# A change to a kernel

A Trainium2 kernel in raw Bass. Each change is traced through the code before it is run; then its result is given, and at the end why.

## The inputs

From the reference program:

~~~python
kernel_name = 'mk_xattn_ffn_d2_seqx_r8_35ece4'
~~~

The reference program's inputs, by name, type and shape:

~~~text
x: float32 [16, 128, 128]
ctx_1024: float32 [16, 120, 128]
L0_xattn_Wq: float32 [128, 128]
L0_xattn_bq: float32 [128]
L0_xattn_Wk: float32 [128, 128]
L0_xattn_bk: float32 [128]
L0_xattn_Wv: float32 [128, 128]
L0_xattn_bv: float32 [128]
L0_xattn_Wo: float32 [128, 128]
L0_xattn_bo: float32 [128]
L0_xattn_w1: float32 [64, 3]
L0_xattn_b1: float32 [64]
L0_xattn_w2: float32 [64, 64]
L0_xattn_b2: float32 [64]
L0_xattn_w3: float32 [1, 64]
L0_xattn_b3: float32 [1]
L0_ffn_norm_scale: float32 [128]
L0_ffn_w_router: float32 [8, 128]
L0_ffn_w_up: float32 [8, 512, 128]
L0_ffn_w_down: float32 [8, 128, 256]
L1_xattn_Wq: float32 [8, 128, 128]
L1_xattn_bq: float32 [8, 128]
L1_xattn_Wk: float32 [8, 128, 128]
L1_xattn_bk: float32 [8, 128]
L1_xattn_Wv: float32 [8, 128, 128]
L1_xattn_bv: float32 [8, 128]
L1_xattn_Wc: float32 [128, 1024]
L1_xattn_bc: float32 [128]
L1_ffn_router_w: float32 [128, 8]
L1_ffn_router_b: float32 [8]
L1_ffn_W1: float32 [8, 128, 64]
L1_ffn_b1: float32 [8, 64]
L1_ffn_W2: float32 [8, 64, 128]
L1_ffn_b2: float32 [8, 128]
~~~

## The kernel

This version passes the check below. Parts that the changes do not touch are left out, as marked.

~~~python
import math
from contextlib import ExitStack
import numpy as np
import concourse.bass as bass
from concourse import mybir
F32 = mybir.dt.float32
F32R = mybir.dt.float32r
BF16 = mybir.dt.bfloat16
U32 = mybir.dt.uint32
ALU = mybir.AluOpType
ACT = mybir.ActivationFunctionType
AX_X = mybir.AxisListType.X
P = 128
NB, LQ, LK, D = 16, 128, 120, 128
H0, DK0 = 16, 8
DH0 = 64
NE = 8
HID0 = 256
H1, E1 = 8, 128
K1, DILATIONS = 64, (1, 2, 4, 8)
F1 = 64
LOG_T_MIN, LOG_T_MAX = math.log(0.1), math.log(10.0)
LN_EPS, RMS_EPS = 1e-5, 1e-6
NEG = -1.0e9
BH = NB * H0
X_GROUPS = 4
# ... lines 27 to 32 stand in the diff
SEQS = 4
GROUPS = NB // SEQS
def shape_constants():
    ident = np.eye(P, dtype=np.float32)
    part = np.arange(P)[:, None]
    headmask = (part // DK0 == np.arange(H0)[None, :]).astype(np.float32)
    mask = np.full((LQ, len(DILATIONS), LK), NEG, np.float64)
    for n, dil in enumerate(DILATIONS):
        count = np.zeros((LQ, LK))
        for l in range(LQ):
            for o in range(K1):
                at = l + (o - (K1 - 1) // 2) * dil
                if 0 <= at < LQ:
                    count[l, min(at, LK - 1)] += 1
        mask[:, n][count > 0] = np.log(count[count > 0])
    iota = np.tile(np.arange(NE, dtype=np.float32), (P, 1))
    sel = np.zeros((P, 3, P), np.float32)
    for c, w in enumerate((1.0 / (LQ * LK * math.sqrt(DK0)), -1.0 / LQ, 1.0 / LQ)):
        sel[c, c, :] = w
    expert_rows = ((part % NE)[:, :, None] == (2 * np.arange(H1_TILES)[:, None] + np.arange(P)[None, :] // F1)[None]
                   ).astype(np.float32)
    halfscale = (part // DK0 % HALF0 == np.arange(HALF0)[None, :]).astype(np.float32) / math.sqrt(DK0)
    groupmask = (part // DK0 % GROUP0 == np.arange(GROUP0)[None, :]).astype(np.float32)
    cols, at, parts = {}, 0, []
    for name, a in (("ident", ident), ("headmask", headmask), ("halfscale", halfscale),
                    ("groupmask", groupmask),
                    ("iota", iota), ("sel", sel.reshape(P, -1)), ("window", mask.reshape(LQ, -1)),
                    ("expert_rows", expert_rows.reshape(P, -1))):
        cols[name] = (at, at + a.shape[1])
        at += a.shape[1]
# ... lines 63 to 78 stand in the diff
    for g in range(2):
        for e in range(per):
            slot(g, e)
    with eng.Fori(2, n) as g:
        for e in range(per):
            slot(g, e)
def reused(eng, sem, b, per=1):
    if not isinstance(b, int) or b >= 2:
        eng.wait_ge(sem, (b - 1) * per)
def build(nc, cols, t, out):
    with ExitStack() as ctx:
        def sb(name, shape, dt=F32):
            return ctx.enter_context(nc.sbuf_tensor(name, shape, dt))[:]
        def shared(name, shape, parts):
            with nc.sbuf_tensor(name, shape, F32) as a:
# ... lines 94 to 97 left out
        psum = ctx.enter_context(nc.psum_tensor("psum", [P, 8, 512], F32))
        BANK_KEEP, BANK_TAIL = 7, 6
        cst = sb("cst", [P, cols["window"][1]])
        ident = cst[:, slice(*cols["ident"])]
        headmask = cst[:, slice(*cols["headmask"])]
        halfscale = cst[:, slice(*cols["halfscale"])]
        groupmask = cst[:, slice(*cols["groupmask"])]
        window = cst[:, slice(*cols["window"])].rearrange("p (n k) -> p n k", n=len(DILATIONS))
        iota = cst[:, slice(*cols["iota"])]
        sel = cst[:, slice(*cols["sel"])].rearrange("p (c q) -> p c q", c=3)
        x = sb("x", [P, NB, D])
        ctxT = sb("ctxT", [P, NB, LK])
        qT, (vo_hi, vo_lo) = shared("qT", [P, NB, LQ], [("vo_hi", [P, H1, D], F32R), ("vo_lo", [P, H1, D], F32R)])
        kT, (c_hi, c_lo) = shared("kT", [P, NB, LK], [("c_hi", [P, 2, LK], F32R), ("c_lo", [P, 2, LK], F32R)])
        w1_hi, w1_lo = sb("w1_hi", [P, NE * F1], F32R), sb("w1_lo", [P, NE * F1], F32R)
        sb("kT_rest", [P, (NB - 4) * LK - 2 * NE * F1])
        v0 = sb("v0", [LK, NB, D])
# ... lines 115 to 121 stand in the diff
        ksum = sb("ksum", [P, NB])
        invt = scored[:, 7 * BH:8 * BH]
        invtT = sb("invtT", [P, NB])
        small = sb("small", [P, 8, BH])
        ones = sb("ones", [P, P])
        onesb = sb("onesb", [P, LK], BF16)
        w4T = sb("w4T", [P, 4, D])
        upT = sb("upT", [P, NE * UP_TILES, P])
        dnT = sb("dnT", [P, NE * DN_TILES, D])
        routerT = sb("routerT", [P, NE])
        w1f = sb("w1f", [P, 3, DH0])
        w1T = sb("w1T", [3, DH0])
        w2T = sb("w2T", [DH0, DH0])
        w3c = sb("w3c", [DH0, P])
        qk1 = sb("qk1", [P, H1, D])
        vo1 = sb("vo1", [P, H1, D])
# ... lines 138 to 140 left out
        bout1 = sb("bout1", [1, D])
        router1 = sb("router1", [P, NE])
        ew1 = sb("ew1", [P, NE, F1])
        ew2 = sb("ew2", [P, H1_TILES, D])
        b2rows = sb("b2rows", [P, D])
# ... lines 146 to 149 left out
        bo0 = sb("bo0", [1, D])
        bout0 = sb("bout0", [1, D])
        bc1 = sb("bc1", [1, D])
# ... lines 153 to 155 left out
        nat0 = sb("nat0", [P, 5, D])
# ... lines 157 to 165 left out
        xn = sb("xn", [P, 2, D])
        xnT = sb("xnT", [P, 2, LQ])
        work, (gm_hi, gm_lo, gT_hi, gT_lo, _, up_lo) = shared("work", [P, 13552], [
            ("gm_hi", [P, SEQS, LQ], F32R), ("gm_lo", [P, SEQS, LQ], F32R), ("gT_hi", [P, P], F32R),
            ("gT_lo", [P, P], F32R), ("work_head", [P, 9456 - 2 * SEQS * LQ - 2 * P], F32),
# ... lines 171 to 174 left out
        upN = area(W_UP, 4096).rearrange("p (t d) -> p t d", d=D)
# ... lines 176 to 179 left out
        wa, (_, up_hi, _, rows_r, _) = shared("wa", [P, 8688], [
            ("wa_head", [P, 3328], F32), ("up_hi", [P, NE * UP_TILES, P], F32R), ("wa_rows", [P, H1_TILES * P], F32),
            ("rows_r", [P, H1_TILES, P], F32R), ("wa_rest", [P, 8688 - 3328 - 4096 - 2 * H1_TILES * P], F32)])
        kexp = wa[:, 0:1920].rearrange("p (z i k) -> p z i k", z=2, i=HALF0)
        prob = wa[:, 3840:7680].rearrange("p (z h k) -> p z h k", z=2, h=H0)
        craw = wa[0:LK, 7680:7936].rearrange("p (z d) -> p z d", z=2)
        xc = wa[:, 7936:8432].rearrange("p (z c) -> p z c", z=2)
        qs = wa[:, 8432:8688].rearrange("p (z q) -> p z q", z=2)
        mrow = wa[:, 0:GROUP0 * LQ].bitcast(BF16).rearrange("p (z c) -> p z c", z=2)
# ... lines 189 to 191 left out
        probT = area(4096, 4096)[0:LK].rearrange("p (z h q) -> p z h q", z=2, h=H0)
# ... lines 193 to 196 left out
        mparts = sb("mparts", [P, 2, 2, LQ], BF16)
# ... lines 198 to 203 left out
        a1T = area(8832, 2048)[0:LK].rearrange("p (z h q) -> p z h q", z=2, h=H1)
        vw = area(10880, 2048)[0:LK].rearrange("p (z h d) -> p z h d", z=2, h=H1)
        cS = area(12928, 240).rearrange("p (z k) -> p z k", z=2)
        d8 = sb("d8", [P, 2, 6, H1])
        h1 = wa[:, 0:1024].rearrange("p (z c) -> p z c", z=2)
        b2blk = wa[:, 1024:1536].rearrange("p (s d) -> p s d", s=SEQS)
        yacc = wa[:, 1536:2048].rearrange("p (s d) -> p s d", s=SEQS)
        hg = area(2048, 2048).rearrange("p (m c) -> p m c", m=H1_TILES)
        expert_rows = wa[:, 7424:7936].rearrange("p (m c) -> p m c", m=H1_TILES)
        lg = small[:, 1, 0:P].rearrange("p (b e) -> p b e", b=NB)
        mx8 = small[:, 1, P:2 * P].rearrange("p (b e) -> p b e", b=NB)
        ix8 = sb("ix8", [P, NB, 8], U32)
        rt = sb("rt", [P, 6, NB])
        u1s = small[:, 2, 0:P].rearrange("p (b h) -> p b h", b=NB)
        bias_rows = small[:, 3, :].rearrange("p (i d) -> p i d", i=2)
# ... lines 219 to 225 stand in the diff
            return psum[0:parts, a:a + n, :]
        keep = psum[:, BANK_KEEP, :]
        logits0 = keep[:, 0:128].rearrange("p (b e) -> p b e", b=NB)
        u1 = keep[:, 128:256].rearrange("p (b e) -> p b e", b=NB)
        logits1 = keep[:, 256:384].rearrange("p (b e) -> p b e", b=NB)
        tail_ps = psum[:, BANK_TAIL, 0:LQ]
        ld_first, ld_w, ld_late, ld_ctx = sem("ld_first"), sem("ld_w"), sem("ld_late"), [sem("ld_ctx0"), sem("ld_ctx1")]
        ld_m = [sem("ld_m0"), sem("ld_m1")]
        ld_x = [sem(f"ld_x{g}") for g in range(X_GROUPS)]
        consts_set = sem("consts_set")
        w0_ps, w0_sb = sem("w0_ps"), sem("w0_sb")
        wt_ps, wt_act, wt_dve = sem("wt_ps"), sem("wt_act"), sem("wt_dve")
        f_dve, f_pe, mlp_pe, mlp_act, temp_dve, l1_pe, l1_dve = (
            sem(n) for n in ("f_dve", "f_pe", "mlp_pe", "mlp_act", "temp_dve", "l1_pe", "l1_dve"))
        ln0_st, ln0_ag, ln0_eps, ln0_r = sem("ln0_st"), sem("ln0_ag"), sem("ln0_eps"), sem("ln0_r")
        a_xn, a_tps, a_xc, a_ctx, a_qkv, a_q, a_k, a_v, a_kexp, a_qkeep = (
            sem("a_" + n) for n in ("xn", "tps", "xc", "ctx", "qkv", "q", "k", "v", "kexp", "qkeep"))
        a_nkeep = sem("a_nkeep")
        a_s, a_max, a_neg, a_exp, a_bn = (sem("a_" + n) for n in ("s", "max", "neg", "exp", "bn"))
# ... lines 245 to 265 left out
        def _(sp):
# ... lines 267 to 281 left out
            assert len(first) == N_FIRST
# ... lines 283 to 309 left out
            assert len(small_loads) + len(large_loads) == N_W
# ... lines 311 to 318 left out
            with sp.Fori(2, NB // 2) as i:
# ... lines 320 to 331 left out
            assert len(late) == N_LATE
# ... lines 333 to 338 left out
            def load_m(b, z):
                reused(sp, b_s, b)
                for g in range(H0 // GROUP0):
# ... lines 342 to 344 left out
            software_pipeline(sp, [(0, load_m)])
            with sp.Fori(0, GROUPS) as g:
                sp.wait_ge(e_acc, g + 1)
                sp.dma_start(out[bass.ds(g * SEQS, SEQS)].rearrange("b t d -> t b d"), yacc[:, :, :]).then_inc(e_out, 16)
# ... lines 349 to 369 left out
        def weight_copies(ns, eng, groups):
            for g in groups:
                eng.wait_ge(wt_ps, g + 1)
                src = psum[:, g % RING_W, :].rearrange("p (i d) -> p i d", d=D)
                if g < ACT_GROUPS:
                    ns.copy(weight_groups()[g][0], src).then_inc(wt_act, 1)
                else:
                    ns.tensor_copy(weight_groups()[g][0], src).then_inc(wt_dve, 1)
        def group_copied(eng, g):
            if g < ACT_GROUPS:
                eng.wait_ge(wt_act, g + 1)
            else:
                eng.wait_ge(wt_dve, g - ACT_GROUPS + 1)
# ... lines 383 to 387 left out
        def _(act):
            for g in range(X_GROUPS):
                act.dma_start(x[:, 4 * g:4 * g + 4, :], t["x"][4 * g:4 * g + 4].rearrange("b t d -> t b d")
                              ).then_inc(ld_x[g], 16)
            act.wait_ge(ld_first, 16 * N_FIRST)
            def a_project(b, z):
                act.wait_ge(a_qkv, b + 1)
                reused(act, a_s, b, 2)
                reused(act, a_qkeep, b)
                nc.scalar.activation(qs[:, z, :], psum[:, 1, 0:LQ], ACT.Identity, bias=bq0,
                                     accum_out=qsum[:, bass.ds(b, 1)]).then_inc(a_q, 1)
                nc.scalar.activation(kT[:, b, :], psum[:, 1, LQ:LQ + LK], ACT.Identity, bias=bk0,
                                     accum_out=ksum[:, bass.ds(b, 1)]).then_inc(a_k, 1)
            def a_turned(b, z):
                act.wait_ge(a_tps, b + 1)
                reused(act, a_qkv, b)
                reused(act, a_ctx, b)
# ... lines 405 to 411 stand in the diff
                    if half == 0:
                        reused(act, a_bn, b, 2)
                    for h, head in enumerate(heads_of(half)):
                        e = nc.scalar.activation(
                            prob[:, z, head, :], psum[:, score_bank(b, half) + h // 4, (h % 4) * LK:(h % 4 + 1) * LK],
                            ACT.Exp, bias=negmax[:, z, head:head + 1])
# ... lines 418 to 424 stand in the diff
            nc.scalar.activation(small[0:DH0, 6, :], psum[0:DH0, 4, 0:BH], ACT.Gelu, bias=b1c[0:DH0]
                                 ).then_inc(mlp_act, 1)
            act.wait_ge(mlp_pe, 2)
            nc.scalar.activation(small[0:DH0, 7, :], psum[0:DH0, 5, 0:BH], ACT.Gelu, bias=b2c[0:DH0]
                                 ).then_inc(mlp_act, 1)
            act.wait_ge(temp_dve, T_CLIPPED)
            nc.scalar.activation(invt[:, :], small[:, 1, :], ACT.Exp, scale=-1.0).then_inc(mlp_act, 1)
            act.wait_ge(temp_dve, T_PARTS)
            for half in range(2):
                act.dma_start(mscratch[:, 8 * half:8 * half + 8].rearrange("c b h q -> (b h) c q"),
                              mparts[:, half, :, :]).then_inc(m_store, 16)
            def b_softmax(half):
                def run(b, z):
                    act.wait_ge(b_s, b + 1)
                    if half == 0:
                        reused(act, b_od, b)
                    nc.scalar.activation(
                        probT[:, z, half * HALF0:(half + 1) * HALF0, :].rearrange("p h q -> p (h q)"),
                        psum[0:LK, 2 * half:2 * half + 2, :].rearrange("p a c -> p (a c)"), ACT.Exp
                    ).then_inc(b_exp, 1)
                return run
            def tail_evict(ph):
                s = tails[ph]
                def run(b, z):
# ... lines 449 to 453 left out
                    else:
                        nc.scalar.copy(xnT[:, z, :], tail_ps).then_inc(s["ev"], 1)
                return run
            def b_split(b, z):
                tiles = bass.ds(b * 2, 2)
                nc.scalar.copy(up_hi[:, tiles, :], upT[:, tiles, :]).then_inc(b_hi, 1)
            act.wait_ge(l1_pe, 2)
            act.wait_ge(wt_dve, N_GROUPS - ACT_GROUPS)
            software_pipeline(act, [(6, tail_evict("b")), (1, b_softmax(0)), (1, b_softmax(1)), (1, b_split)], peel=8)
# ... lines 463 to 465 left out
            def c_slot(g, e):
# ... lines 467 to 470 left out
                if isinstance(g, int) and g == 0:
                    if e == ROUTE_SLOT:
                        route_exp(0)
                    if e == NE - 1:
                        nc.scalar.copy(vo_hi[:, :, :], vo1[:, :, :]).then_inc(rounded, 1)
                        act.wait_ge(ld_late, 16 * (N_LATE + 1))
                        nc.scalar.copy(w1_hi[:, :], ew1.rearrange("p n f -> p (n f)")).then_inc(rounded, 1)
                        nc.scalar.copy(rows_r[:, :, :], expert_rows).then_inc(rounded, 1)
# ... lines 479 to 484 left out
            def d_vw_copy(b, z):
                act.wait_ge(d_vwp, b + 1)
                reused(act, d_y, b)
                nc.scalar.copy(vw[:, z].rearrange("p h d -> p (h d)"),
# ... lines 489 to 496 left out
            def d_aT_copy(b, z):
                act.wait_ge(d_tp, b + 1)
                nc.scalar.copy(a1T[:, z].rearrange("p h q -> p (h q)"),
                               psum[0:LK, 4:6, :].rearrange("p a c -> p (a c)")).then_inc(d_aT, 1)
            software_pipeline(act, [(6, tail_evict("d")), (3, d_vw_copy), (1, d_softmax), (3, d_aT_copy)], peel=8)
            route_exp(1)
            def e_slot(g, m):
                v = g * H1_TILES + m
                act.wait_ge(e_h, v + 1)
                if not isinstance(v, int) or v >= 2:
# ... lines 507 to 511 left out
        def _(pool):
# ... lines 513 to 522 left out
            for g in range(X_GROUPS):
                of = slice(4 * g, 4 * g + 4)
                pool.wait_ge(ln0_ag, g + 1)
                nc.gpsimd.tensor_scalar(rstd0[:, of], mean0[:, of, 1], LN_EPS, None, ALU.add).then_inc(ln0_eps, 1)
# ... lines 527 to 530 left out
            def a_keep_context(b, z):
                pool.wait_ge(a_xc, b + 1)
                nc.gpsimd.tensor_copy(ctxT[:, b, :], xc[:, z, LQ:LQ + LK]).then_inc(a_ctx, 1)
# ... lines 534 to 536 left out
            def a_keep_max(b, z):
                pool.wait_ge(a_neg, b * 2 + 2)
                nc.gpsimd.tensor_copy(rowneg[:, bass.ds(b * H0, H0)], negmax[:, z, :]).then_inc(a_nkeep, 1)
            def a_expand(b, z):
                pool.wait_ge(a_k, b + 1)
                reused(pool, a_s, b, 2)
                nc.gpsimd.tensor_tensor(kexp[:, z], kT[:, b, :].unsqueeze(1).to_broadcast([P, HALF0, LK]),
                                        halfscale.unsqueeze(2).to_broadcast([P, HALF0, LK]), ALU.mult
                                        ).then_inc(a_kexp, 1)
            software_pipeline(pool, [(1, a_keep_context), (1, a_expand), (1, a_keep), (3, a_keep_max)], peel=6)
            def tail_rstd(ph):
                s = tails[ph]
                def run(b, z):
                    pool.wait_ge(s["ag"], b + 1)
                    if ph == "b":
                        reused(pool, s["xr"], b)
                        nc.gpsimd.tensor_tensor(rstd[:, z, 0:2], mv[:, z, 1:2].to_broadcast([P, 2]), both[:, 0, :],
                                                ALU.mult).then_inc(s["pool"], 1)
                        pool.wait_ge(s["pool"], b * 3 + 1)
                        nc.gpsimd.tensor_tensor(rstd[:, z, 2:4], rstd[:, z, 0:2], both[:, 1, :], ALU.add
# ... lines 557 to 562 left out
                    nc.gpsimd.tensor_tensor(rstd[:, z, 0:1], mv[:, z, 1:2], eps[:, 1:2], ALU.add).then_inc(s["pool"], 1)
# ... lines 564 to 566 left out
            def tail_keep(ph):
                s = tails[ph]
                def run(b, z):
                    pool.wait_ge(s["ev"], b + 1)
                    if ph != "c":
                        nc.gpsimd.tensor_copy(x_hi[:, b, :], xnT[:, z, :]).then_inc(x_rounded[ph], 1)
                        pool.wait_ge(x_rounded[ph], b + 1)
                        nc.gpsimd.tensor_tensor(x_lo[:, b, :], xnT[:, z, :], x_hi[:, b, :].bitcast(F32), ALU.subtract
# ... lines 575 to 578 left out
            def b_stage(b, z):
# ... lines 580 to 582 left out
                nc.gpsimd.tensor_copy(
                    vpad[:, z].rearrange("p g (i c) -> p g i c", c=40)[:, :, :, 0:DK0],
                    v0[:, b, :].rearrange("p (g i j) -> p g i j", g=4, j=DK0)).then_inc(b_v, 1)
# ... lines 586 to 588 left out
            nc.gpsimd.memset(wa[:, 0:GROUP0 * LQ], 0.0).then_inc(mrow_zero, 1)
# ... lines 590 to 592 left out
            def b_split(b, z):
                tiles = bass.ds(b * 2, 2)
                pool.wait_ge(b_hi, b + 1)
                nc.gpsimd.tensor_tensor(up_lo[:, tiles, :], upT[:, tiles, :], up_hi[:, tiles, :].bitcast(F32), ALU.subtract
                                        ).then_inc(b_lo, 1)
            software_pipeline(pool, [(0, b_stage), (3, tail_rstd("b")), (2, b_split), (6, tail_keep("b"))], peel=8)
# ... lines 599 to 604 left out
            nc.gpsimd.tensor_tensor(vo_lo[:, :, :], vo1[:, :, :], vo_hi[:, :, :].bitcast(F32), ALU.subtract
                                    ).then_inc(halved, 1)
            nc.gpsimd.tensor_tensor(w1_lo[:, :], ew1.rearrange("p n f -> p (n f)"), w1_hi[:, :].bitcast(F32), ALU.subtract
                                    ).then_inc(halved, 1)
            with pool.Fori(1, GROUPS) as g:
                c_tails(g)
            def d_stage(b, z):
# ... lines 612 to 615 left out
                nc.gpsimd.tensor_tensor(c_lo[:, z, :], cS[:, z, :], c_hi[:, z, :].bitcast(F32), ALU.subtract
                                        ).then_inc(d_cs, 1)
            software_pipeline(pool, [(2, d_stage), (4, tail_rstd("d")), (6, tail_keep("d"))], peel=8)
        @block.vector
        def _(dve):
            nc.vector.memset(ones[:, :], 1.0).then_inc(consts_set, 1)
            for g in range(H0 // GROUP0):
# ... lines 623 to 625 left out
            for g in range(X_GROUPS):
                dve.wait_ge(ld_x[g], 16)
                for b in range(4 * g, 4 * g + 4):
                    i = nc.vector.bn_stats(bn0[:, b, :], x[:, b, :])
# ... lines 630 to 635 left out
            nc.vector.tensor_copy(w4T[:, :, :], psum[:, 0, :].rearrange("p (i d) -> p i d", i=4)).then_inc(w0_sb, 1)
# ... lines 637 to 643 left out
            def carrier():
                n = len(carriers)
                carriers.append(sem(f"carried{n}"))
                def stats_wait(b, *waits):
                    for s, v in waits + ((carriers[n], b),):
                        if not isinstance(v, int) or v > 0:
# ... lines 650 to 652 left out
            def a_norm(b, z):
                if isinstance(b, int) and b == 1:
                    dve.wait_ge(w0_ps, 3)
                    nc.vector.tensor_copy(w1f.rearrange("p c h -> p (c h)"), psum[:, 5, 0:3 * DH0]).then_inc(w0_sb, 1)
                    nc.vector.tensor_copy(bout0[:, :], psum[0:1, 5, 256:256 + D]).then_inc(w0_sb, 1)
                reused(dve, a_tps, b)
                if isinstance(b, int) and b % 4 == 0 and b < 4 * X_GROUPS:
                    dve.wait_ge(ln0_r, b // 4 + 1 if b == 0 else X_GROUPS)
                nc.vector.tensor_scalar(xn[:, z, :], x[:, b, :], mean0[:, b, 0:1], rstd0[:, bass.ds(b, 1)],
                                        ALU.subtract, ALU.mult).then_inc(a_xn, 1)
            def a_rowmax(half):
                def run(b, z):
                    dve.wait_ge(a_s, b * 2 + half + 1)
                    if half == 0:
                        reused(dve, a_exp, b, 2)
                        reused(dve, a_nkeep, b)
                    nc.vector.tensor_reduce(
                        negmax[:, z, :].rearrange("p (a c h) -> p a c h", a=2, c=2)[:, :, half],
                        banks(score_bank(b, half), 2)[:, :, 0:4 * LK].rearrange("p a (h k) -> p a h k", k=LK),
                        AX_X, ALU.max, negate=True).then_inc(a_neg, 1)
                return run
            def a_stats(half):
# ... lines 675 to 709 stand in the diff
            weight_copies(nc.vector, dve, range(ACT_GROUPS, N_GROUPS - 3))
            dve.wait_ge(mlp_pe, 3)
            nc.vector.tensor_scalar(small[:, 0, :], psum[:, 4, 256:512], b3c, LOG_T_MIN, ALU.add, ALU.max
                                    ).then_inc(temp_dve, 1)
            dve.wait_ge(temp_dve, 1)
            nc.vector.tensor_scalar(small[:, 1, :], small[:, 0, :], LOG_T_MAX, math.log(2.0), ALU.min, ALU.add
                                    ).then_inc(temp_dve, 1)
            dve.wait_ge(mlp_act, 3)
            nc.vector.scalar_tensor_tensor(out=small[:, 2, :], in0=rowneg[:, :], scalar=math.sqrt(DK0),
                                           in1=invt[:, :], op0=ALU.mult, op1=ALU.mult).then_inc(temp_dve, 1)
            nc.vector.tensor_tensor(small[:, 3, :].rearrange("p (b h) -> p b h", b=NB),
                                    invt.rearrange("p (b h) -> p b h", b=NB),
                                    headmask.unsqueeze(1).to_broadcast([P, NB, H0]), ALU.mult).then_inc(temp_dve, 1)
            dve.wait_ge(temp_dve, 4)
            nc.vector.tensor_reduce(invtT[:, :], small[:, 3, :].rearrange("p (b h) -> p b h", b=NB), AX_X, ALU.add
                                    ).then_inc(temp_dve, 1)
            dve.wait_ge(mlp_pe, 4)
            turned = psum[:, 5, 0:BH].rearrange("p (a q) -> p a q", a=2)
            nc.vector.tensor_copy(mparts[:, :, 0, :], turned).then_inc(temp_dve, 1)
            dve.wait_ge(temp_dve, 6)
            nc.vector.tensor_tensor(mparts[:, :, 1, :], turned, mparts[:, :, 0, :], ALU.subtract
# ... lines 731 to 736 left out
            nc.vector.tensor_copy(bout1[:, :], psum[0:1, 6, 256:256 + D]).then_inc(l1_dve, 1)
            def b_expand(b, z):
                reused(dve, b_s, b)
                nc.vector.scalar_tensor_tensor(out=qexp[:, z], in0=qT[:, b, :].unsqueeze(1).to_broadcast([P, GROUP0, LQ]),
                                               scalar=invtT[:, bass.ds(b, 1)],
                                               in1=groupmask.unsqueeze(2).to_broadcast([P, GROUP0, LQ]),
                                               op0=ALU.mult, op1=ALU.mult).then_inc(b_qexp, 1)
            def b_recip(b, z):
                dve.wait_ge(b_od, b + 1)
                reused(dve, b_oT, b)
                nc.vector.reciprocal(rden[:, z, :], psum[:, 4, LQ:2 * LQ]).then_inc(b_rden, 1)
            def b_norm(b, z):
                dve.wait_ge(b_rden, b + 1)
                reused(dve, b_y, b)
                nc.vector.tensor_tensor(oT[:, z, :], psum[:, 4, 0:LQ], rden[:, z, :], ALU.mult).then_inc(b_oT, 1)
            def add_bias(layer, done):
                def run(b, z):
                    if layer == 0 and isinstance(b, int) and b == 0:
# ... lines 755 to 758 left out
                    nc.vector.tensor_tensor(x[:, b, :], x[:, b, :], bias_rows[:, 1 - layer, :], ALU.add).then_inc(done, 1)
                return run
            def b_residual(b, z):
                dve.wait_ge(b_y, b + 1)
                dve.wait_ge(b_xb, b + 1)
                nc.vector.tensor_tensor(x[:, b, :], psum[:, 5, 0:D], x[:, b, :], ALU.add).then_inc(b_x1, 1)
            def tail_stats(ph, ready):
                s, stats_wait = tails[ph], carrier()
                def run(b, z, count=None):
                    stats_wait(b, (ready, b + 1 if count is None else count), (s["ag"], b - 1))
                    nc.vector.bn_stats(bn6[:, z, :], x[:, b, :]).then_inc(s["bn"], 1)
# ... lines 770 to 776 left out
            def tail_norm(ph):
                s, pool_per, at = tails[ph], *((3, 0) if ph == "b" else (2, 1))
                def run(b, z):
# ... lines 780 to 784 left out
                    nc.vector.tensor_scalar(xn[:, z, :], x[:, b, :], mv[:, z, 0:1], rstd[:, z, at:at + 1],
                                            ALU.subtract, ALU.mult).then_inc(s["xn"], 1)
                return run
            def tail_rms(b, z):
                s = tails["b"]
                reused(dve, s["tp"], b)
                nc.vector.tensor_scalar(xr[:, z, :], x[:, b, :], mv[:, z, 0:1], rstd[:, z, 1:2],
                                        ALU.subtract, ALU.mult).then_inc(s["xr"], 1)
                dve.wait_ge(s["xn"], b + 1)
                dve.wait_ge(s["xr"], b + 1)
                nc.vector.tensor_tensor(x[:, b, :], x[:, b, :], xn[:, z, :], ALU.add).then_inc(b_x, 1)
            software_pipeline(dve, [(0, b_expand), (5, tail_norm("b")), (5, tail_rms),
                                    (3, b_residual), (3, tail_stats("b", b_x1)), (2, add_bias(0, b_xb)), (2, b_recip),
                                    (3, tail_aggr("b")), (2, b_norm)], peel=8)
            def route(n, logits, bias):
# ... lines 800 to 808 left out
                else:
                    done(nc.vector.tensor_tensor(lg[:, :, :], logits, bias.unsqueeze(1).to_broadcast([P, NB, NE]),
                                                 ALU.add))
# ... lines 812 to 819 left out
                done(nc.vector.tensor_tensor(rt[:, 0, :], mx8[:, :, 1], mx8[:, :, 0], ALU.subtract))
# ... lines 821 to 823 left out
                done(nc.vector.tensor_scalar(rt[:, 2, :], rt[:, 1, :], 1.0, None, ALU.add))
                after_all()
                done(nc.vector.reciprocal(rt[:, 3, :], rt[:, 2, :]))
                after_all()
                done(nc.vector.tensor_tensor(rt[:, 2, :], rt[:, 1, :], rt[:, 3, :], ALU.mult))
# ... lines 829 to 833 left out
                for j in range(2):
                    done(nc.vector.tensor_tensor(oh[:, j], oh[:, j], rt[:, 3 - j, :].unsqueeze(2).to_broadcast([P, NB, NE]),
                                                 ALU.mult))
                after_all()
                done(nc.vector.tensor_tensor(gate[:, :, :], oh[:, 0], oh[:, 1], ALU.add))
                after_all()
                assert count[0] == at + R_COUNT
# ... lines 841 to 844 left out
            def c_hidden(g, e):
                u = g * NE + e
                for j in range(DN_TILES):
# ... lines 848 to 850 left out
                    if not isinstance(u, int) or u >= 2:
                        dve.wait_ge(c_dn, u - 1)
                    nc.vector.tensor_tensor(hT[:, e % 2, j, :], psum[:, 2 * j, :], silu[:, j, :], ALU.mult
                                            ).then_inc(c_h, 1)
            def c_accumulate(g, e):
# ... lines 856 to 859 left out
                for sq in range(SEQS):
                    b = g * SEQS + sq
                    i = nc.vector.scalar_tensor_tensor(out=x[:, b, :], in0=psum[:, 4 + e % 2, sq * D:(sq + 1) * D],
                                                       scalar=gate[:, b, e:e + 1], in1=x[:, b, :],
                                                       op0=ALU.mult, op1=ALU.add)
# ... lines 865 to 873 left out
            def c_slot(g, e):
                c_hidden(g, e)
                if isinstance(g, int) and g == 0 and e == ROUTE_SLOT:
# ... lines 877 to 879 left out
                elif not isinstance(g, int) or g:
                    c_accumulate(g - 1, NE - 1)
                if not isinstance(g, int) or g:
# ... lines 883 to 891 left out
            def d_queries(b, z):
                dve.wait_ge(d_q, b + 1)
                reused(dve, d_s, b)
                nc.vector.tensor_tensor(q2[:, z].rearrange("p (a h) q -> p a h q", a=2),
                                        psum[:, 0:2, :].rearrange("p a (h q) -> p a h q", q=LQ),
                                        cvec.rearrange("p (a h) -> p a h", a=2).unsqueeze(3).to_broadcast([P, 2, 4, LQ]),
                                        ALU.add).then_inc(d_q2, 1)
            def d_scores(b, z):
                dve.wait_ge(d_s, b + 1)
                reused(dve, d_exp, b)
                for a in range(2):
                    i = nc.vector.tensor_tensor(
                        s1[:, z, 4 * a:4 * a + 4, :].rearrange("p (n i) k -> p n i k", n=2),
                        psum[:, 2 + a, 0:4 * LK].rearrange("p (n i k) -> p n i k", n=2, i=2),
                        window[:, 2 * a:2 * a + 2, :].unsqueeze(2).to_broadcast([P, 2, 2, LK]), ALU.add)
# ... lines 907 to 912 left out
                nc.vector.tensor_tensor(d8[:, z, 2, :], u1s[:, b, :], d8[:, z, 0, :], ALU.subtract).then_inc(d_mu, 1)
                dve.wait_ge(d_mu, b + 1)
                nc.vector.tensor_tensor(d8[:, z, 3, :], u1s[:, b, :], d8[:, z, 2, :], ALU.subtract).then_inc(d_sh, 1)
            def d_weights(b, z):
                dve.wait_ge(d_exp, b + 1)
                reused(dve, d_a, b)
                nc.vector.reciprocal(d8[:, z, 1, :], d8[:, z, 4, :]).then_inc(d_rs, 1)
                dve.wait_ge(d_rs, b + 1)
                reused(dve, d_tp, b)
                nc.vector.tensor_tensor(a1[:, z], e1[:, z], d8[:, z, 1, :].unsqueeze(2).to_broadcast([P, H1, LK]),
                                        ALU.mult).then_inc(d_a, 1)
            def d_residual(b, z):
                dve.wait_ge(d_y, b + 1)
                dve.wait_ge(d_xb, b + 1)
                nc.vector.tensor_tensor(x[:, b, :], psum[:, BANK_TAIL, 128:128 + D], x[:, b, :], ALU.add
                                        ).then_inc(d_x, 1)
            dve.wait_ge(tails["c"]["lg"], NB)
            nc.vector.tensor_tensor(u1s[:, :, :], u1, ubias.unsqueeze(1).to_broadcast([P, NB, H1]), ALU.add
                                    ).then_inc(d_u, 1)
            dve.wait_ge(d_u, 1)
            software_pipeline(dve, [(5, tail_norm("d")), (1, d_scores), (0, d_queries), (2, d_weights),
                                    (2, add_bias(1, d_xb)), (4, d_residual), (4, tail_stats("d", d_x)), (4, tail_aggr("d"))], peel=8)
            def e_bias(g):
                for sq in range(SEQS):
                    i = nc.vector.tensor_scalar(b2blk[:, sq, :], b2rows[:, :], headmask[:, bass.ds(g * SEQS + sq, 1)],
                                                None, ALU.mult)
# ... lines 939 to 945 left out
            nc.vector.tensor_tensor(gT_lo[:, :], gateT[:, :], gT_hi[:, :].bitcast(F32), ALU.subtract).then_inc(e_gts, 1)
            dve.wait_ge(e_gts, 3)
            def e_mask(g):
                if not isinstance(g, int) or g:
                    dve.wait_ge(e_gps, g * H1_TILES)
                for sq in range(SEQS):
                    row = headmask[:, bass.ds(g * SEQS + sq, 1)]
                    nc.vector.tensor_scalar(gm_hi[:, sq, :], gT_hi[:, :].bitcast(F32), row, None, ALU.mult)
                    i = nc.vector.tensor_scalar(gm_lo[:, sq, :], gT_lo[:, :].bitcast(F32), row, None, ALU.mult)
                i.then_inc(e_gm, 1)
            def e_residual(g):
                dve.wait_ge(e_y, g + 1)
                if not isinstance(g, int) or g:
                    dve.wait_ge(e_out, g * 16)
                nc.vector.tensor_tensor(yacc.rearrange("p s d -> p (s d)"), psum[:, 4, :],
                                        x[:, bass.ds(g * SEQS, SEQS), :].rearrange("p s d -> p (s d)"), ALU.add
                                        ).then_inc(e_acc, 1)
            def e_slot(g, m):
                v = g * H1_TILES + m
                if m == 0:
                    e_mask(g)
                    if not isinstance(g, int) or g:
# ... lines 968 to 971 left out
                nc.vector.tensor_tensor(hg[:, m, :], psum[:, 2 + m % 2, :], h1[:, m % 2, :], ALU.mult).then_inc(e_hg, 1)
# ... lines 973 to 975 left out
        def _(pe):
# ... lines 977 to 979 left out
            for i in range(4):
                m = turn(psum[:, 0, i * D:(i + 1) * D], nat0[:, i, :], P)
# ... lines 982 to 990 left out
                nc.tensor.matmul(psum[:, 5, c * DH0:(c + 1) * DH0], sel[0:3, c, :], w1T[:, :], start=True, stop=True)
            nc.tensor.matmul(psum[0:1, 5, 256:256 + D], bv0, w4T[:, 3, :], start=True, stop=False)
            nc.tensor.matmul(psum[0:1, 5, 256:256 + D], ones[0:1, 0:1], bo0[:, :], start=False, stop=True
                             ).then_inc(w0_ps, 1)
            def a_turn(b, z):
                pe.wait_ge(a_xn, b + 1)
                pe.wait_ge(ld_ctx[z], (b - z + 2) * 8)
                if not isinstance(b, int) or b >= 1:
                    pe.wait_ge(a_xc, b)
                turn(psum[:, 0, 0:LQ], xn[:, z, :], P)
                turn(psum[:, 0, LQ:LQ + LK], craw[:, z, :], LK).then_inc(a_tps, 1)
            def a_project(b, z):
                pe.wait_ge(a_xc, b + 1)
                if not isinstance(b, int) or b >= 1:
                    pe.wait_ge(a_k, b)
# ... lines 1006 to 1019 stand in the diff
                                             kexp[rows, z, 4 * half:4 * half + 4].rearrange("p i k -> p (i k)"),
# ... lines 1021 to 1035 stand in the diff
            def weights(groups):
                for g in groups:
                    if g >= RING_W:
                        group_copied(pe, g - RING_W)
                    if g == WC_GROUPS[-1] + 3:
                        group_copied(pe, WC_GROUPS[-1])
                    for i, ops in enumerate(weight_groups()[g][1]):
                        dst = psum[:, g % RING_W, i * D:(i + 1) * D]
                        m = turn(dst, ops[1], P) if ops[0] == "turn" else \
                            nc.tensor.matmul(dst, ops[1], ops[2], start=True, stop=True)
                    m.then_inc(wt_ps, 1)
            weights(range(ACT_GROUPS))
            pe.wait_ge(f_dve, 5)
            for c, feature in enumerate((small[:, 4, :], rowneg[:, :], small[:, 2, :])):
                m = nc.tensor.matmul(psum[0:DH0, 4, 0:BH], w1f[:, c, :], feature, start=(c == 0), stop=(c == 2))
            m.then_inc(mlp_pe, 1)
            weights(range(ACT_GROUPS, ACT_GROUPS + 3))
            pe.wait_ge(mlp_act, 1)
            nc.tensor.matmul(psum[0:DH0, 5, 0:BH], w2T[:, :], small[0:DH0, 6, :], start=True, stop=True
                             ).then_inc(mlp_pe, 1)
            weights(range(ACT_GROUPS + 3, N_GROUPS - 3))
            pe.wait_ge(mlp_act, 2)
            nc.tensor.matmul(psum[:, 4, 256:512], w3c[:, :], small[0:DH0, 7, :], start=True, stop=True
                             ).then_inc(mlp_pe, 1)
            pe.wait_ge(l1_dve, 1)
            group_copied(pe, WC_GROUPS[-1])
            nc.tensor.matmul(psum[:, 6, 2 * H1:3 * H1], ones[:, :], bqk[:, :], start=True, stop=True)
            nc.tensor.matmul(psum[0:1, 6, 256:256 + D], ones[0:1, 0:1], bc1[:, :], start=True, stop=False)
            for h in range(H1):
                m = nc.tensor.matmul(psum[0:1, 6, 256:256 + D], bqk1[:, 2, h:h + 1], wcT[:, h, :],
                                     start=False, stop=(h == H1 - 1))
            m.then_inc(l1_pe, 1)
            pe.wait_ge(temp_dve, T_SCALED)
            for half in range(2):
                m = turn(psum[:, 5, half * P:(half + 1) * P], small[:, 2, half * P:(half + 1) * P], P)
            m.then_inc(mlp_pe, 1)
            weights(range(N_GROUPS - 3, N_GROUPS))
            def tail_turn(ph):
                s = tails[ph]
                def run(b, z):
                    pe.wait_ge(s["xr" if ph == "b" else "xn"], b + 1)
                    if not isinstance(b, int) or b >= 1:
                        pe.wait_ge(s["ev"], b)
                    if ph == "d":
                        pe.wait_ge(d_x, min(b + 2, NB) if isinstance(b, int) else b + 2)
# ... lines 1081 to 1088 left out
            def b_scores(b, z):
                pe.wait_ge(b_qexp, b + 1)
                pe.wait_ge(b_kt, b + 1)
                if not isinstance(b, int) or b >= 1:
                    pe.wait_ge(b_exp, b * 2)
                for g in range(H0 // GROUP0):
# ... lines 1095 to 1098 left out
                for g in range(H0 // GROUP0):
# ... lines 1100 to 1102 left out
            def b_output(b, z):
                pe.wait_ge(b_exp, b * 2 + 2)
                pe.wait_ge(b_v, b + 1)
                if not isinstance(b, int) or b >= 1:
                    pe.wait_ge(b_oT, b)
                for c, pad in ((0, None), (1, opad)):
                    for i in range(4):
                        for g in range(4):
                            w = vpad[:, z, g, 32 * i:32 * i + 32] if pad is None else pad[:, 32 * i:32 * i + 32]
                            m = nc.tensor.matmul(psum[32 * g:32 * g + 32, 4, c * LQ:(c + 1) * LQ], w,
                                                 probT[:, z, 4 * g + i, :], start=(i == 0), stop=(i == 3))
                m.then_inc(b_od, 1)
            def b_project(b, z):
                pe.wait_ge(b_oT, b + 1)
                if not isinstance(b, int) or b >= 1:
                    pe.wait_ge(b_x1, b)
                nc.tensor.matmul(psum[:, 5, 0:D], oT[:, z, :], w4T[:, 3, :], start=True, stop=True).then_inc(b_y, 1)
            pe.wait_ge(l1_dve, 5)
            for i, row in enumerate((bout1, bout0)):
                m = nc.tensor.matmul(psum[:, 6, 256 + i * D:256 + (i + 1) * D], ones[0:1, :], row[:, :],
# ... lines 1123 to 1125 left out
            software_pipeline(pe, [(6, tail_turn("b")), (1, b_scores), (3, b_project), (2, b_output),
                                   (6, tail_logits("b", logits0, routerT))], peel=8)
            def c_up_project(g, e):
                columns = lambda a: a[:, bass.ds(g * SEQS, SEQS), :].rearrange("p b q -> p (b q)")
                for j in range(DN_TILES):
                    v = (g * NE + e) * DN_TILES + j
                    if not isinstance(v, int) or v >= DN_TILES:
# ... lines 1133 to 1139 left out
            def c_down_project(g, e):
                u = g * NE + e
                pe.wait_ge(c_h, (u + 1) * DN_TILES)
                if not isinstance(u, int) or u >= 2:
                    pe.wait_ge(c_acc, u - 1)
                for sq in range(SEQS):
                    for j in range(DN_TILES):
                        m = nc.tensor.matmul(psum[:, 4 + e % 2, sq * D:(sq + 1) * D],
                                             hT[:, e % 2, j, sq * LQ:(sq + 1) * LQ], dnT[:, e * DN_TILES + j, :],
# ... lines 1149 to 1151 left out
            def c_slot(g, e):
                tails_too = not isinstance(g, int) or g > 0
# ... lines 1154 to 1169 left out
            def d_queries(b, z):
                if not isinstance(b, int) or b >= 1:
                    pe.wait_ge(d_q2, b)
                for h in range(H1):
                    m = nc.tensor.matmul(psum[:, h // 4, (h % 4) * LQ:(h % 4 + 1) * LQ], qk1[:, h, :], xT[:, b, :],
                                         start=True, stop=True)
                m.then_inc(d_q, 1)
            def d_scores(b, z):
                pe.wait_ge(d_q2, b + 1)
                if not isinstance(b, int) or b >= 1:
# ... lines 1180 to 1184 left out
            def d_values(b, z):
                pe.wait_ge(d_cs, b + 1)
                if not isinstance(b, int) or b >= 1:
# ... lines 1188 to 1195 left out
            def d_turn(b, z):
                pe.wait_ge(d_a, b + 1)
                pe.wait_ge(d_vw, b + 1)
                for h in range(H1):
                    m = turn(psum[0:LK, 4 + h // 4, (h % 4) * LQ:(h % 4 + 1) * LQ], a1[:, z, h, :], P)
                m.then_inc(d_tp, 1)
            def d_output(b, z):
                pe.wait_ge(d_aT, b + 1)
                pe.wait_ge(d_vw, b + 1)
                if not isinstance(b, int) or b >= 1:
                    pe.wait_ge(d_x, b)
                reused(pe, tails["d"]["ev"], b)
                dst = psum[:, BANK_TAIL, 128:128 + D]
# ... lines 1209 to 1214 left out
            software_pipeline(pe, [(1, d_scores), (6, tail_turn("d")), (3, d_values), (0, d_queries), (3, d_turn),
                                   (4, d_output), (6, tail_logits("d", logits1, router1))], peel=8)
            pe.wait_ge(tails["d"]["keep"], NB)
            def e_hidden(g, m):
                v = g * H1_TILES + m
                if not isinstance(v, int) or v >= 2:
                    pe.wait_ge(e_g, v - 1)
                group = bass.ds(g * SEQS, SEQS)
# ... lines 1223 to 1226 left out
            def e_gates(g, m):
                v = g * H1_TILES + m
                pe.wait_ge(e_gm, g + 1)
                if not isinstance(v, int) or v >= 2:
# ... lines 1231 to 1235 left out
            def e_output(g):
                pe.wait_ge(e_b2, g + 1)
                pe.wait_ge(e_hg, (g + 1) * H1_TILES)
                if not isinstance(g, int) or g:
                    pe.wait_ge(e_acc, g)
                for sq in range(SEQS):
                    dst = psum[:, 4, sq * D:(sq + 1) * D]
                    nc.tensor.matmul(dst, gateT[:, :], b2blk[:, sq, :], start=True, stop=False)
                    for m in range(H1_TILES):
                        mm = nc.tensor.matmul(dst, hg[:, m, sq * LQ:(sq + 1) * LQ], ew2[:, m, :],
# ... lines 1246 to 1251 left out
            def e_slot(g, m):
                if not isinstance(g, int) or g or m >= 2:
                    e_hidden(g, m)
                if m == 0 and (not isinstance(g, int) or g):
# ... lines 1256 to 1264 left out
def kernel(**inputs):
# ... lines 1266 to 1276 left out
    out = nc.dram_tensor("out_0_dram", (NB, LQ, D), F32, kind="ExternalOutput").ap()
# ... lines 1278 to 1280 left out
~~~

## The check

Each version is built for the chip and then run in the instruction-level simulator with its race detector on. The run must end, and the outputs must be finite and agree with the reference within bounds. A version can fail by a data race, a semaphore race, a deadlock, NaN or inf, wrong values, a read of memory that it has not written, or a refusal by the build. The simulator fills memory that was never written with NaN and refuses most reads of bytes that still belong to an earlier tile.

## Change 1, to the kernel above

~~~diff
--- before.py
+++ after.py
@@ -27,6 +27,7 @@
 HALF0 = H0 // 2
 GROUP0, GROUP_ROWS = 4, 32
 HALF_ROWS = HALF0 * DK0
+SCORE_RING = 3
 UP_TILES = 2 * HID0 // P
 DN_TILES = HID0 // P
 H1_TILES = NE * F1 // P
@@ -63,16 +64,17 @@
         parts.append(a.astype(np.float32))
     return cols, np.ascontiguousarray(np.concatenate(parts, axis=1))
 def software_pipeline(eng, stages, n=NB, peel=4):
-    assert all(lag <= peel - 2 for lag, _ in stages) and (n - peel) % 2 == 0
+    assert peel == n or all(lag <= peel - 2 for lag, _ in stages) and (n - peel) % 2 == 0
     def step(b, parity):
         for lag, stage in stages:
             if not isinstance(b, int) or 0 <= b - lag < n:
                 stage(b - lag, (parity - lag) % 2)
     for b in range(peel):
         step(b, b % 2)
-    with eng.Fori(0, (n - peel) // 2) as i:
-        for parity in range(2):
-            step(i * 2 + (peel + parity), parity)
+    if n > peel:
+        with eng.Fori(0, (n - peel) // 2) as i:
+            for parity in range(2):
+                step(i * 2 + (peel + parity), parity)
     for b in range(n, n + peel):
         step(b, b % 2)
 def slots(eng, slot, per, n=GROUPS):
@@ -115,7 +117,7 @@
         xT, (x_hi,) = shared("xT", [P, NB, LQ], [("x_hi", [P, NB, LQ], F32R)])
         scored, (x_lo,) = shared("scored", [P, 8 * BH], [("x_lo", [P, NB, LQ], F32R)])
         gate = sb("gate", [P, NB, NE])
-        bnout = scored[:, 0:6 * BH].rearrange("p (r s) -> p r s", s=6)
+        bnout = scored[:, 0:3 * BH].rearrange("p (r s) -> p r s", s=6)
         rowneg = scored[:, 6 * BH:7 * BH]
         negmax = sb("negmax", [P, 2, H0])
         qsum = sb("qsum", [P, NB])
@@ -219,7 +221,7 @@
         oh = small[:, 0, :].rearrange("p (j b e) -> p j b e", j=2, b=NB)
         mscratch = nc.dram_tensor("mscratch", (2, NB, H0, LQ), BF16, kind="Internal").ap()
         def score_bank(b, half):
-            return 3 + 2 * half
+            return 2 + (2 * b + half) % SCORE_RING * 2
         def heads_of(half):
             return [HALF0 * g + 4 * half + i for g in range(2) for i in range(4)]
         def banks(a, n, parts=P):
@@ -405,7 +407,7 @@
                 nc.scalar.copy(xc[:, z, :], psum[:, 0, 0:LQ + LK]).then_inc(a_xc, 1)
             def a_values(b, z):
                 act.wait_ge(a_qkv, b + 1)
-                nc.scalar.copy(v0[:, b, :], psum[0:LK, 2, 0:D]).then_inc(a_v, 1)
+                nc.scalar.copy(v0[:, b, :], psum[0:LK, 1, LQ + LK:LQ + LK + D]).then_inc(a_v, 1)
             def a_softmax(half):
                 def run(b, z):
                     act.wait_ge(a_neg, b * 2 + half + 1)
@@ -418,7 +420,7 @@
                     e.then_inc(a_exp, 1)
                 return run
             software_pipeline(act, [(1, a_turned), (3, a_softmax(0)), (3, a_softmax(1)), (1, a_project), (1, a_values)],
-                              peel=6)
+                              peel=NB)
             weight_copies(nc.scalar, act, range(ACT_GROUPS))
             act.wait_ge(ld_w, 16 * N_W)
             act.wait_ge(mlp_pe, 1)
@@ -675,35 +677,28 @@
                 stats_wait = carrier()
                 def run(b, z):
                     stats_wait(b, (a_exp, b * 2 + half + 1))
-                    for h in heads_of(half):
-                        s = nc.vector.bn_stats(bnout[:, bass.ds(b * H0 + h, 1), :].rearrange("p a s -> p (a s)"),
-                                               prob[:, z, h, :])
+                    for h in heads_of(half)[::2]:
+                        s = nc.vector.bn_stats(
+                            bnout[:, bass.ds(b * HALF0 + h // 2, 1), :].rearrange("p a s -> p (a s)"),
+                            prob[:, z, h:h + 2, :].rearrange("p h k -> p k h"))
                     s.then_inc(a_bn, 1)
                 return run
-            software_pipeline(dve, [(0, a_norm), (3, a_rowmax(0)), (4, a_stats(1)), (3, a_rowmax(1)), (3, a_stats(0))], peel=6)
+            software_pipeline(dve, [(0, a_norm), (3, a_rowmax(0)), (4, a_stats(1)), (3, a_rowmax(1)), (3, a_stats(0))], peel=NB)
             dve.wait_ge(a_nkeep, NB)
             dve.wait_ge(a_k, NB)
             dve.wait_ge(a_bn, 2 * NB)
-            mean_e, m2_e, mean_o, m2_o = (bnout[:, :, i] for i in (1, 2, 4, 5))
-            HALF_KEYS = LK // 2
-            nc.vector.tensor_tensor(small[:, 0, :], mean_e, mean_o, ALU.add)
-            nc.vector.tensor_tensor(small[:, 1, :], mean_e, mean_o, ALU.subtract)
+            stats = bnout.rearrange("p r (j s) -> p r j s", j=2)
+            of_pairs = lambda i: small[:, i, :].rearrange("p (r j) -> p r j", j=2)
+            nc.vector.tensor_tensor(of_pairs(2), stats[:, :, :, 1], stats[:, :, :, 1], ALU.mult)
             nc.vector.tensor_tensor(small[:, 5, 0:NB], qsum[:, :], ksum[:, :], ALU.mult).then_inc(f_dve, 1)
             dve.wait_ge(f_dve, 1)
-            nc.vector.tensor_tensor(small[:, 2, :], small[:, 0, :], small[:, 0, :], ALU.mult)
-            nc.vector.tensor_tensor(small[:, 3, :], small[:, 1, :], small[:, 1, :], ALU.mult)
+            nc.vector.reciprocal(small[:, 0, :], small[:, 2, :])
             nc.vector.tensor_tensor(small[:, 4, :].rearrange("p (b h) -> p b h", b=NB),
                                     small[:, 5, 0:NB].unsqueeze(2).to_broadcast([P, NB, H0]),
                                     headmask.unsqueeze(1).to_broadcast([P, NB, H0]), ALU.mult).then_inc(f_dve, 1)
             dve.wait_ge(f_dve, 2)
-            nc.vector.scalar_tensor_tensor(out=small[:, 1, :], in0=small[:, 3, :], scalar=HALF_KEYS / 2.0, in1=m2_e,
-                                           op0=ALU.mult, op1=ALU.add)
-            nc.vector.reciprocal(small[:, 0, :], small[:, 2, :]).then_inc(f_dve, 1)
-            dve.wait_ge(f_dve, 3)
-            nc.vector.tensor_tensor(small[:, 3, :], small[:, 1, :], m2_o, ALU.add).then_inc(f_dve, 1)
-            dve.wait_ge(f_dve, 4)
-            nc.vector.scalar_tensor_tensor(out=small[:, 2, :], in0=small[:, 3, :],
-                                           scalar=1.0 / ((LK - 1) * HALF_KEYS ** 2), in1=small[:, 0, :],
+            nc.vector.scalar_tensor_tensor(out=of_pairs(2), in0=stats[:, :, :, 2],
+                                           scalar=1.0 / ((LK - 1) * LK ** 2), in1=of_pairs(0),
                                            op0=ALU.mult, op1=ALU.mult).then_inc(f_dve, 1)
             dve.wait_ge(ld_w, 16 * N_W)
             nc.vector.tensor_tensor(bqk[:, :], bqk1[:, 0], bqk1[:, 1], ALU.mult).then_inc(l1_dve, 1)
@@ -1006,14 +1001,14 @@
                     pe.wait_ge(a_v, b)
                 nc.tensor.matmul(psum[:, 1, 0:LQ], w4T[:, 0, :], xc[:, z, 0:LQ], start=True, stop=True)
                 nc.tensor.matmul(psum[:, 1, LQ:LQ + LK], w4T[:, 1, :], xc[:, z, LQ:LQ + LK], start=True, stop=True)
-                nc.tensor.matmul(psum[0:LK, 2, 0:D], xc[:, z, LQ:LQ + LK], w4T[:, 2, :], start=True, stop=True
+                nc.tensor.matmul(psum[0:LK, 1, LQ + LK:LQ + LK + D], xc[:, z, LQ:LQ + LK], w4T[:, 2, :], start=True, stop=True
                                  ).then_inc(a_qkv, 1)
             def a_scores(half):
                 def run(b, z):
                     pe.wait_ge(a_q, b + 1)
                     pe.wait_ge(a_kexp, b + 1)
-                    if not isinstance(b, int) or b >= 1:
-                        pe.wait_ge(a_exp, b * 2 + half - 1)
+                    if 2 * b + half >= SCORE_RING:
+                        pe.wait_ge(a_exp, 2 * b + half - SCORE_RING + 1)
                     for g in range(2):
                         rows = slice(HALF_ROWS * g, HALF_ROWS * (g + 1))
                         m = nc.tensor.matmul(psum[:, score_bank(b, half) + g, 0:4 * LK], qs[rows, z, :],
@@ -1021,15 +1016,15 @@
                                              start=True, stop=True)
                     m.then_inc(a_s, 1)
                 return run
-            software_pipeline(pe, [(3, a_scores(0)), (1, a_turn), (3, a_scores(1)), (1, a_project)], peel=6)
+            software_pipeline(pe, [(3, a_scores(0)), (1, a_turn), (3, a_scores(1)), (1, a_project)], peel=NB)
             pe.wait_ge(ld_w, 16 * N_W)
+            pe.wait_ge(a_exp, 2 * NB)
             small1 = keep[:, 384:384 + 2 * H1]
             for h in range(H1):
                 nc.tensor.matmul(small1[:, h:h + 1], l1N[:, 1, h, :], bqk1[:, 0, h:h + 1], start=True, stop=True)
                 m = nc.tensor.matmul(small1[:, H1 + h:H1 + h + 1], l1N[:, 0, h, :], bqk1[:, 1, h:h + 1],
                                      start=True, stop=True)
             m.then_inc(l1_pe, 1)
-            pe.wait_ge(a_exp, 2 * NB)
             pe.wait_ge(a_xc, NB)
             pe.wait_ge(a_k, NB)
             pe.wait_ge(a_v, NB)
~~~

### Trace

1. Hunks in order.
- `SCORE_RING = 3` is added.
- `software_pipeline` allows `peel == n` and skips the `Fori` then.
- `bnout` shrinks from 6*BH to 3*BH columns of `scored`.
- `score_bank` becomes `2 + (2 * b + half) % SCORE_RING * 2`, so it uses PSUM banks 2 to 7.
- `a_values` (ACT) reads V from bank 1, columns 248:376.
- The ACT pipeline gets peel=NB.
- `a_stats` (DVE) runs one `bn_stats` per pair of heads; the DVE pipeline gets peel=NB.
- The feature arithmetic on `small` is rewritten, with fewer increments of `f_dve`.
- PE writes V into bank 1; `a_scores` waits on a new `a_exp` value; the PE pipeline gets peel=NB.
- `pe.wait_ge(a_exp, 2 * NB)` moves above the `small1` matmuls.

2. Pipeline helper. With peel = n = 16, steps 0 to 15 run with int b, no loop is emitted, and steps 16 to 31 drain. For lag 3, b-lag runs 0 to 15; at step 18 it is 15, with parity (0-3)%2 = 1 = 15%2. The assertion passes through `peel == n`. Each stage runs 16 times. `2 * b + half >= SCORE_RING` needs an int, and b is an int on PE, ACT and DVE. Pool keeps peel=6 and calls no `score_bank`. In `a_norm`, b = 8 and b = 12 now also meet `ln0_r` >= 4, the value that b = 4 already waited for. That adds nothing blocking.

3. Does the ring of three release its banks correctly? Let v = 2b+half. v=0 takes banks 2,3; v=1 takes 4,5; v=2 takes 6,7; v=3 takes 2,3 again and waits `a_exp` >= 3-3+1 = 1, so the exps of v=0 are complete. Middle: b=7, half=1, v=15, slot 0, wait 13, which covers v=12. Last: v=31, slot 1, wait 29, which covers v=28. ACT runs softmax(0) before softmax(1) of each b, so the counts follow v. DVE's row maximum reads the same banks, but `act.wait_ge(a_neg, b * 2 + half + 1)` puts it before the exps. The exps of one v release together through the last one; the Trainium skill states that ScalarE's queue is strict FIFO.

4. Do `qs`, `kexp`, `prob` and `negmax` depend on the old, stricter wait? `qs` and `kexp` are guarded by `reused(..., a_s, b, 2)`: at b=2 the wait is 2, so both halves of b=0 are scored. `prob` has `reused(act, a_bn, b, 2)`, and `negmax` has `a_exp` and `a_nkeep`. None relies on the relaxed bank wait, and the new waits are lower than the old ones (2b-2 against 2b-1, 2b-1 against 2b), so they add no blocking.

5. Bank 5 at the start. DVE copies `w1f` and `bout0` out of bank 5 inside `a_norm(1)`. The first score write to bank 5 is v=1, at PE step 3, after `a_turn(2)` waited `a_xn` >= 3. DVE raises that after the copies, in queue order. Bank 4,5 is therefore free by then. Bank 2 was formerly first written by `a_project(0)` and now by v=0, later. The w0 lines 982 to 990 are left out.

6. V in bank 1. The columns end at 376, below 512, and one bank holds them. The three matmuls each have `start=True, stop=True`; as the Trainium skill's PSUM page says, a start clears only bits, not data, so Q and K survive. ACT waits `a_qkv` b+1 for all three reads. PE's next project waits both `a_k` and `a_v` at b. No PE write meets an ACT read in bank 1.

7. Bank 7 now carries scores, and `small1` lies in `keep`, bank 7. The `a_exp` >= 32 wait stands before those matmuls, so the last reader is finished. Other `keep` regions belong to later phases.

8. Pair statistics. `heads_of(0)[::2]` = 0,2,8,10 gives rows b*8 + 0,1,4,5; half 1 gives 4,6,12,14 and rows 2,3,6,7. The 128 rows times 6 fill exactly 768 columns. The operand is [P,120,2] with steps 1 and 120, so even elements are head h and odd elements head h+1. The old code used fields 1,2 and 4,5 as mean and m2 of even and odd elements, so each head's own figures land in one half of the row. `stats[..., 1]` in (r, j) order gives 256 columns in b*16+h order. The Trainium skill does not say how `bn_stats` walks a stepped two-dimensional free pattern.

9. Is the formula the same? The old value was m2 / ((119)*60^2*(mean_e+mean_o)^2) with mean_e+mean_o = 2*mean, which is m2 / (119*120^2*mean^2). The new value is m2 * 1/(119*120^2) * 1/mean^2. Equal.

10. Order inside the new arithmetic. The square goes to slot 2, then the product to slot 5 with the increment to 1, then wait 1; reciprocal to slot 0, product to slot 4 with the increment to 2, wait 2; the final product to slot 2 with an increment. Each un-incremented writer sits ahead of an incremented one and the consumer waits for that. The read-after-write hazards are covered.

11. Which waits use `f_dve`? Increments before: slot 5 product (1), slot 4 product (2), reciprocal (3), add (4), final (5). Increments after: slot 5 product (1), slot 4 product (2), final (3). The consumer is on PE, printed and in no hunk:
`weights(range(ACT_GROUPS))`
`pe.wait_ge(f_dve, 5)`
The PE hunks end at `pe.wait_ge(a_v, NB)`, above it. So PE waits for 5 and the printed increments end at 3.

12. Could an unseen line supply two more? In the passing version DVE's five increments matched its own waits 1, 2, 3, 4 and then PE's 5, so an extra increment elsewhere is unlikely. Later DVE code cannot help: after `weight_copies` it stands at `dve.wait_ge(mlp_pe, 3)`, and `mlp_pe` gets its first increment only from the feature matmuls behind PE's wait. ACT stands at `act.wait_ge(mlp_pe, 1)`. PE waits on DVE, and DVE and ACT wait on PE. SP and Pool show no `f_dve` increment in their printed lines.

13. Weighing. The bank ring, the V move and the pair statistics hold on the printed lines; the stepped `bn_stats` operand is the one residual doubt about the build or values. The `f_dve` shortfall, 3 against 5, is met on every schedule, right after phase a. The forecast is a stall of PE at `f_dve` >= 5, with ACT and DVE stopped behind `mlp_pe`.

Verdict before the run: it deadlocks (chance of passing: 3 in 100).

### Result

The version deadlocked.

~~~text
DeadlockException: Deadlock detected!
simulate(): machine quiescent with 68 timeline(s) still parked — deadlock:
  core 0 I-136: parked on SemWait { wait: SyncWait { sync_type: semaphore, id: 144, ant_name: Some("m_store"), wait_mode: sem_ge_imm, wait_value: Some(32), wait_reg: None }, receive_overhead_ns: 0 }
  core 0 I-1550: parked on SemWait { wait: SyncWait { sync_type: semaphore, id: 122, ant_name: Some("l1_pe"), wait_mode: sem_ge_imm, wait_value: Some(2), wait_reg: None }, receive_overhead_ns: 35 }
  core 0 I-2551: parked on SemWait { wait: SyncWait { sync_type: semaphore, id: 114, ant_name: Some("wt_ps"), wait_mode: sem_ge_imm, wait_value: Some(10), wait_reg: None }, receive_overhead_ns: 7 }
[cut]
~~~

## Trying a fix

Steps 11 and 12 found this: `f_dve` ends at 3 and PE waits for 5. In the message, I-1550 waits for `l1_pe` at 2 and I-2551 for `wt_ps` at 10, both raised by PE behind that wait; I-136 waits for `m_store` at 32, raised by ACT after `mlp_pe`.

~~~diff
--- before.py
+++ after.py
@@ -1041,5 +1041,5 @@
                     m.then_inc(wt_ps, 1)
             weights(range(ACT_GROUPS))
-            pe.wait_ge(f_dve, 5)
+            pe.wait_ge(f_dve, 3)
             for c, feature in enumerate((small[:, 4, :], rowneg[:, :], small[:, 2, :])):
                 m = nc.tensor.matmul(psum[0:DH0, 4, 0:BH], w1f[:, c, :], feature, start=(c == 0), stop=(c == 2))
~~~

The third increment of `f_dve` sits on the product written to `small[:, 2, :]`, the last feature; slot 4 is covered by the second, which DVE awaited first. So 3 is reached and covers all three feature operands. The `Fori` loops and other semaphores are untouched. The remaining risk is what the stall hid: bank 7 and `keep`, the stepped `bn_stats` operand, and left-out lines that read the statistics. Chance of passing: 85 in 100.

The patched version passed the check.

The run confirms that a wait for 3 lets the program end with values inside the bounds and no reported race; the patched version was not run on a chip. The patch cures the fault and keeps the whole change, with no added order. That `wt_ps` at 10 lies behind PE's wait rests on the left-out value of `ACT_GROUPS`. The bank ring, the V move and the pair statistics passed together; none was tested alone.

## Why change 1 failed

A `wait_ge` passes only once its semaphore has reached the count it names, and only the code's own increments raise the semaphore. Before the change, five increments of `f_dve` met PE's wait for 5 exactly, and the fifth marked the final product. That mark is now the third, so the wait must move with it. A chip would hang too: the Trainium skill's page on debugging hangs names unsatisfiable semaphore waits as a cause. Not run on a chip.

The trace in hindsight. The forecast of the trace was right, and by the real cause. Step 11 decided it.

Step 12 is false in "after `weight_copies` it stands at `dve.wait_ge(mlp_pe, 3)`", and step 13 repeats it with "ACT and DVE stopped behind `mlp_pe`". DVE stops earlier, inside `weight_copies`: its first group there needs `wt_ps` = `ACT_GROUPS` + 1, and PE stops after `ACT_GROUPS` increments. ACT does stand at `mlp_pe`.

Step 12's exclusion of further `f_dve` increments and step 7's "Other `keep` regions belong to later phases" rested partly on left-out lines. The patched version keeps the bank ring, the V move and the stepped `bn_stats` operand, so step 8's doubt is settled for the build and the simulator only.

To carry over. When a rewrite removes, adds or moves increments of a semaphore, recount that semaphore's total and compare it with every absolute wait on it, including waits on other engines outside the diff's hunks.
